# A change to a kernel

A Trainium2 kernel in raw Bass. Each change is traced through the code before it is run; then its result is given, and at the end why.

## The inputs

From the reference program:

~~~python
kernel_name = 'mk_xattn_ffn_d1_seqx_r8_b8fdf1'
~~~

The reference program's inputs, by name, type and shape:

~~~text
x: float32 [64, 64, 128]
ctx_1024: float32 [64, 64, 128]
L0_xattn_Wq: float32 [128, 128]
L0_xattn_bq: float32 [128]
L0_xattn_Wkv: float32 [256, 128]
L0_xattn_bkv: float32 [256]
L0_xattn_q_gamma: float32 [8]
L0_xattn_k_gamma: float32 [8]
L0_ffn_w1: float32 [128, 512]
L0_ffn_b1: float32 [512]
L0_ffn_w2: float32 [512, 128]
L0_ffn_b2: float32 [128]
~~~

## The kernel

This version passes the check below. Parts that the changes do not touch are left out, as marked.

~~~python
from contextlib import ExitStack
import numpy as np
import concourse.bass as bass
from concourse import mybir
F32 = mybir.dt.float32
F16 = mybir.dt.float16
I32 = mybir.dt.int32
ALU = mybir.AluOpType
ACT = mybir.ActivationFunctionType
AX = mybir.AxisListType
P = 128
BATCH, SEQ, DIM = 64, 64, 128
TOKENS = BATCH * SEQ
HEADS, DH = 16, 8
FF = 512
TILES = TOKENS // P
STEPS = TILES // 2
PAIRS = HEADS // 2
ROWS = 32
KT = HEADS * ROWS // P
SIDE = 2 * HEADS * ROWS
K_BASE = SIDE + ROWS
VW = 16
VB = 5
GT = 4
GROUPS = TILES // GT
GTOK = GT * P
CH = FF // P
UNITS = 2
# ... lines 30 to 32 left out
RC = 4 * HEADS + 4
LN_EPS = 1e-5
# ... lines 35 to 38 left out
def xattn_ffn(nc, x_d, ctx_d, wq_d, bq_d, wkv_d, bkv_d, gq_d, gk_d, w1_d, b1_d, w2_d, b2_d, out_d):
    x_tok = x_d.rearrange("b n d -> (b n) d").rearrange("(t p) d -> p t d", p=P)
    c_tok = ctx_d.rearrange("b n d -> (b n) d").rearrange("(t p) d -> p t d", p=P)
# ... lines 42 to 47 stand in the diff
        return not isinstance(n, int) or 0 <= n < count
    ctx = ExitStack()
    with ctx:
        def sb(name, shape, dt=F32):
            return ctx.enter_context(nc.sbuf_tensor(name, shape, dt))
        def ps(name, shape, dt=F32):
            return ctx.enter_context(nc.psum_tensor(name, shape, dt))
        ident = sb("ident", [P, P])
        ident16 = sb("ident16", [P, P], F16)
        pick16 = sb("pick16", [P, P], F16)
        minus_half = sb("minus_half", [P, 4])
        rms_eps = sb("rms_eps", [P, 1])
# ... lines 60 to 64 left out
        wq_c = sb("wq_c", [P, DIM])
        wkv_raw = sb("wkv_raw", [P, 2, DIM])
        wqT = sb("wqT", [P, DIM])
        wqgT = sb("wqgT", [P, DIM])
# ... lines 69 to 74 stand in the diff
        gqk = sb("gqk", [P, DH])
        w1 = sb("w1", [P, FF])
        w1_last = sb("w1_last", [P, FF])
        w2 = sb("w2", [P, CH, DIM])
        B_K, B_2, B_END = 0, DIM, 2 * DIM
        BR = 96
        b_rows = sb("b_rows", [BR, B_END])
        b_rest = sb("b_rest", [BR, B_END])
        b_parts = sb("b_parts", [P, B_END], F16)
        one_row = sb("one_row", [1, P])
        x_all = sb("x_all", [P, TOKENS])
        c_in = [sb(f"c_in{k}", [P, 2, DIM]) for k in range(2)]
        stats = [sb(f"stats{k}", [P, 4, 3]) for k in range(2)]
        stats_guard = sb("stats_guard", [P, 6])
        moments = sb("moments", [P, 1, 2])
        var_eps = sb("var_eps", [P, 4])
        rstd = [sb(f"rstd{k}", [P, 4]) for k in range(2)]
        xn2_all = sb("xn2_all", [P, TOKENS])
        xn = sb("xn", [P, 2, DIM])
        xcT = sb("xcT", [P, 2, 2, P])
        qk_sq = sb("qk_sq", [P, 2, 2, DIM])
        ms = sb("ms", [P, RC])
        ms_ln = sb("ms_ln", [P, RC])
        rms_inv = sb("rms_inv", [P, RC])
        qk_hat = sb("qk_hat", [P, 2, 2, DIM])
        parts = [sb(f"parts{k}", [P, 2 * K_BASE + 32], F16) for k in range(2)]
        def side(buf, which):
            return parts[buf][:, K_BASE * which:K_BASE * which + SIDE]
        def slot(buf, which, n):
            return side(buf, which).rearrange("p (g s d) -> p g s d", s=4, d=DH)[:, :, n, :]
# ... lines 105 to 109 left out
        partsT = [sb(f"partsT{buf}", [P, 2, 2, KT, P], F16) for buf in range(2)]
# ... lines 111 to 114 left out
        den_inv = sb("den_inv", [P, 2 * HEADS])
# ... lines 116 to 118 left out
        minus_max = sb("minus_max", [P, TILES * HEADS], F16)
        row_max = sb("row_max", [P, 4, KT])
# ... lines 121 to 126 stand in the diff
        frac = [sb(f"frac{u}", [P, UW], I32) for u in range(UNITS)]
        g_lo = [sb(f"g_lo{k}", [P, UW]) for k in range(3)]
        y_raw = [sb(f"y_raw{u}", [P, UW]) for u in range(UNITS)]
        act_q = [sb(f"act_q{u}", [P, UW // GTOK, GTOK]) for u in range(UNITS)]
        banks_p = ps("banks_p", [P, 2048])
        bank_in = banks_p[:, 0:512]
        bank_x = banks_p[:, 512:1024]
        bank_qk = banks_p[:, 1024:1536]
        bank_o = banks_p[:, 1536:2048]
        g_hi = banks_p[:, 512:1536]
        qg_k = banks_p[:, 768:1792].rearrange("p (w r) -> p w r", w=2)[:, :, 0:2 * DIM]
        bank_turn = bank_o.bitcast(F16)
# ... lines 139 to 152 stand in the diff
            actq0_used ff_proj ffr_ready y_ready y_stored tail_sum tail_act tail_proj tail_rounded tail_ready""".split()
        S = {n: ctx.enter_context(nc.semaphore(n)) for n in names}
        def wait(eng, name, value):
            if not isinstance(value, int) or value > 0:
                eng.wait_ge(S[name], value)
        def wait_alone(eng, name, value):
            wait(eng, name, value)
            if not isinstance(value, int):
# ... lines 161 to 166 stand in the diff
            with eng.If(bits > SAFE_BITS):
                if before is not None:
# ... lines 169 to 171 left out
                eng.wait_ge(S["g_done"], TILES + 1)
        def tok(step_or_group, tile, tiles_per):
            return bass.ds((step_or_group * tiles_per + tile) * P, P)
        @block.sync
        def _(sp):
            def load_x(s):
                wait(sp, "x_loaded", s * 16)
                sp.dma_start(x_all[:, bass.ds(s * 2 * P, 2 * P)].rearrange("p (t d) -> p t d", t=2),
                             x_tok[:, bass.ds(s * 2, 2), :]).then_inc(S["x_loaded"], 16)
            def load_c(s, par):
                wait(sp, "c_loaded", s * 16)
# ... lines 183 to 191 stand in the diff
            sp.dma_start(b_rows[:, B_2:B_END], b2_d.unsqueeze(0).to_broadcast([BR, DIM])).then_inc(S["b2_loaded"], 16)
            load_x(2)
            load_x(3)
            def guard(t):
                sp.wait_ge(S["g_done"], t + 1)
                sp.dma_start(x_guard[:], x_tok[:, t, :]).then_inc(S["g_loaded"], 16)
                sp.dma_start(c_guard[:], c_tok[:, t, :]).then_inc(S["g_loaded"], 16)
            def turn_parts(s):
                sp.wait_ge(S["hi_ready"], s + 1)
                sp.wait_ge(S["shift_ready"], s + 1)
                sp.wait_ge(S["lo_ready"], s + 1)
                wait(sp, "scores_ready", 4 * (s - 1))
# ... lines 204 to 211 stand in the diff
                if runs(s + 4, STEPS):
                    load_x(s + 4)
                if s == 3:
                    sp.dma_start(w1[:], w1_d).then_inc(S["ffw_loaded"], 16)
                if s == 4:
                    sp.dma_start(w1_last[:], w1_d[DIM - 1:DIM, :].to_broadcast([P, FF])).then_inc(S["ffw_loaded"], 16)
# ... lines 218 to 234 left out
        def _(pool):
# ... lines 236 to 238 left out
            g.affine_select(out=ident[:], in_=ident[:], compare_op=ALU.not_equal, fill=1.0, base=0,
                            pattern=[[-1, P]], channel_multiplier=1).then_inc(S["identity_ready"], 1)
            g.memset(minus_half[:], -0.5).then_inc(S["consts_set"], 1)
            pool.wait_ge(S["consts_set"], 1)
            for k in range(2):
                g.memset(v_blk[k][:], 0.0).then_inc(S["v_cleared"], 1)
            pool.wait_ge(S["v_cleared"], 2)
            pool.wait_ge(S["v_template"], 3)
# ... lines 247 to 254 stand in the diff
                st, rs = stats[i % 2], rstd[i % 2]
                if first:
# ... lines 257 to 285 stand in the diff
                wait(pool, f"parts_t{s % 2}", 32 * (s // 2))
                g.tensor_copy(slot(s % 2, 0, 3)[:, :, 0].rearrange("p (t k i) -> p t k i", t=2, i=4),
                              minus_max[:, s * 2 * HEADS:(s + 1) * 2 * HEADS].rearrange("p (t i k) -> p t k i", t=2, i=4)).then_inc(S["shift_ready"], 1)
            def lows(s):
                wait(pool, "hi_ready", s + 1)
                wait(pool, f"parts_t{s % 2}", 32 * (s // 2))
                g.tensor_tensor(low_slot[s % 2], qk_hat[:].rearrange("p w t (h d) -> p w (t h) d", d=DH), high_slots[s % 2][:, :, :, 0, :],
                                ALU.subtract).then_inc(S["lo_ready"], 1)
            def residual(s):
                wait(pool, "attn_ready", s + 1)
                xs = x_all[:, bass.ds(s * 2 * P, 2 * P)]
                g.tensor_tensor(xs, xs, attn[:], ALU.add).then_inc(S["x1_ready"], 1)
# ... lines 298 to 303 stand in the diff
                if runs(i - 3, STEPS) and i >= STEPS - 2:
                    residual(i - 3)
# ... lines 306 to 325 stand in the diff
                wait(pool, "slope_done", n + 1)
                if gr + 1 < GROUPS:
# ... lines 328 to 330 left out
                g.tensor_tensor(y_raw[u][:], g_lo[n % 3][:], y_raw[u][:], ALU.add).then_inc(S[f"gelu{u}_done"], 1)
            step(STEPS + 1)
            for gr in range(GROUPS - 1):
                f_interpolate(gr, 0)
                if gr == 0:
                    step(STEPS + 2)
                f_interpolate(gr, 1)
            f_interpolate(GROUPS - 1, 0)
        @block.scalar
        def _(act):
# ... lines 341 to 347 stand in the diff
                    act.wait_ge(S["v_template"], 3)
                a.activation(v_blk[k][:].rearrange("p b q h e -> p (b q) (h e)"),
                             v_blank[:].unsqueeze(1).to_broadcast([P, 4 * PAIRS, 2 * VW]), ACT.Copy).then_inc(S["v_blanked"], 1)
            def copy_in(s):
                wait(act, "in_t", s + 1)
                wait(act, "v_proj", s)
                a.activation(xcT[:].rearrange("p a t n -> p (a t n)"), bank_in, ACT.Copy).then_inc(S["in_t_copied"], 1)
            def square(s):
                wait(act, "qk_proj", s + 1)
                wait(act, "ms_ready", s)
                a.activation(qk_sq[:].rearrange("p w t d -> p (w t d)"), bank_qk, ACT.Square).then_inc(S["qk_squared"], 1)
            def rms(s):
                wait(act, "ms_ready", s + 1)
                cols = 4 * HEADS
                if with_rms(s - 2):
                    cols = RC if s >= 5 else RC - 2
                    wait(act, "ln_var", s + 2)
                a.activation(ms_ln[:, 0:cols], ms[:, 0:cols], ACT.Ln, bias=rms_eps[:], scale=1.0 / DH).then_inc(S["ms_logged"], 1)
# ... lines 366 to 372 stand in the diff
                wait(act, "pv_done", s + 1)
                wait(act, "out_back", s)
                a.activation(outT[:].rearrange("p t g n -> p (t g n)"), bank_o, ACT.Copy).then_inc(S["outT_copied"], 1)
# ... lines 376 to 379 left out
            def step(i):
                if runs(i - 1, STEPS):
                    exps(i - 1, 0)
                    exps(i - 1, 1)
                if runs(i + 2, STEPS):
                    copy_in(i + 2)
                if runs(i - 1, STEPS):
                    exps(i - 1, 2)
                if runs(i - 2, STEPS):
                    copy_outT(i - 2)
                if runs(i - 1, STEPS):
                    exps(i - 1, 3)
                if runs(i + 2, STEPS):
# ... lines 393 to 417 stand in the diff
                wait(act, "x2_t", gr + 1)
                wait(act, "h_proj", UNITS * (gr - 1))
                a.activation(x2T[gr % 2][:], bank_in, ACT.Copy, scale=FIX).then_inc(S["x2_t_copied"], 1)
# ... lines 421 to 440 left out
            def unit(stage, n):
                if n < UNITS * GROUPS:
                    stage(n // UNITS, n % UNITS)
# ... lines 444 to 480 left out
        def _(dve):
# ... lines 482 to 499 left out
            for buf in range(2):
                v.memset(slot(buf, 1, 3)[:, :, 0], 1.0).then_inc(S["parts_zeroed"], 1)
            dve.wait_ge(S["pick_set"], 1)
            for part in range(3):
                v.memset(pick16[32 * part:32 * part + 1, :], 1.0).then_inc(S["consts_ready"], 1)
            v.memset(minus_max[:], 0.0).then_inc(S["g_done"], 1)
            def by_token(s):
# ... lines 507 to 518 stand in the diff
                v.tensor_reduce(ms[:, 0:4 * HEADS], qk_sq[:].rearrange("p w t (h d) -> p (w t h) d", d=DH), AX.X, ALU.add).then_inc(S["ms_ready"], 1)
            def normalise(s):
                wait(dve, "rms_ready", s + 1)
# ... lines 522 to 527 left out
            def highs(s):
                wait(dve, "qk_normed", s + 1)
                wait(dve, f"parts_t{s % 2}", 32 * (s // 2))
                hat = qk_hat[:].rearrange("p w t (h d) -> p w (t h) d", d=DH)
                v.tensor_copy(high_slots[s % 2], hat.unsqueeze(3).to_broadcast([P, 2, 2 * HEADS, 2, DH])).then_inc(S["hi_ready"], 1)
            def bias_v(s):
# ... lines 534 to 539 left out
                for half in range(2):
                    rows = slice(64 * half, 64 * half + 64)
# ... lines 542 to 545 left out
            def heads_out(s):
# ... lines 547 to 551 left out
                v.tensor_tensor(attn[:].rearrange("p (c d) -> p c d", d=DH), o[:, :, 0:DH],
                                den_inv[:].unsqueeze(2).to_broadcast([P, 2 * HEADS, DH]), ALU.mult).then_inc(S["attn_ready"], 1)
            def step(i):
                if runs(i + 1, STEPS):
                    normalise(i + 1)
                    highs(i + 1)
                if runs(i - 3, STEPS):
# ... lines 559 to 578 stand in the diff
            for gg in range(2):
                v.tensor_copy(wqT[:].rearrange("p (g f i d) -> p g i f d", g=2, f=2, d=DH)[:, gg],
                              bank_x[:, 64 * gg:64 * gg + 64].rearrange("p (i f d) -> p i f d", f=2, d=DH)).then_inc(S["wq_ready"], 1)
            done = 8
            def setup(instruction, then=True):
                nonlocal done
# ... lines 585 to 605 left out
            v.tensor_reduce(bound_sq[:], gqk_sq[:], AX.X, ALU.max).then_inc(S["bound_sq_ready"], 1)
# ... lines 607 to 613 left out
            for half in range(2):
                rows = slice(64 * half, 64 * half + 64)
                for gg in range(2):
                    setup(v.tensor_copy(bv_rep[rows, :, gg, :], kv[rows, 8 * gg + half:8 * gg + 8:2, :, 1]), then=False)
            dve.wait_ge(S["bk_ready"], 2)
            dve.wait_ge(S["setup_dve"], done)
            def guard(t):
                dve.wait_ge(S["g_loaded"], 2 * 16 * t + 32)
# ... lines 622 to 638 stand in the diff
                                    banks_s[j][:].rearrange("p (i k n) -> p i k n", i=2, n=64)[:, :, 0:KT, :],
                                    AX.X, ALU.max).then_inc(S["g_max"], 1)
                dve.wait_ge(S["g_max"], 2 * t + 2)
                v.tensor_scalar(minus_max[:, bass.ds(t * HEADS, HEADS)], row_max[:].rearrange("p i k -> p (i k)"),
                                -1.0, LOWEST_SHIFT, ALU.mult, ALU.max).then_inc(S["g_done"], 1)
# ... lines 644 to 651 left out
            for stage in range(2, 5):
                bias_parts(slice(0, B_END), stage, "b_ready")
            for i in range(1, STEPS - 2):
                step(i)
                if i == 7:
                    dve.wait_ge(S["ffw_loaded"], 16 * 3)
                    v.tensor_tensor(w1[:], w1[:], w1_last[:], ALU.subtract).then_inc(S["ffn_ready"], 1)
# ... lines 659 to 664 stand in the diff
            def f_segment(gr, u):
                n = UNITS * gr + u
# ... lines 667 to 690 left out
            def f_out(gr):
                wait(dve, "ffr_ready", gr + 1)
                xs = x_all[:, gr * GTOK:(gr + 1) * GTOK]
                v.scalar_tensor_tensor(xs, bank_o, ROUND / FIX, xs, ALU.subtract, ALU.add).then_inc(S["y_ready"], 1)
            def group(gr):
                f_rise(gr, 0)
                f_slope(gr, 0)
                if gr >= 1:
# ... lines 699 to 704 stand in the diff
                if gr == 0:
                    heads_out(STEPS - 1)
# ... lines 707 to 713 left out
                    ln2_statistics(STEPS - 1)
            round_first(0)
# ... lines 716 to 730 stand in the diff
            lo = g_lo[(UNITS * GROUPS - 1) % 3]
            dve.wait_ge(S["slope_done"], UNITS * GROUPS)
            dve.wait_ge(S["ff_proj"], last)
            for c in range(2):
                cols = slice(GTOK * c, GTOK * c + GTOK)
                v.tensor_tensor(y_raw[1][:, cols], lo[:, cols], y_raw[1][:, cols], ALU.add).then_inc(S["tail_sum"], 1)
# ... lines 737 to 741 left out
            for half in range(2):
                dve.wait_ge(S["tail_rounded"], half + 1)
                xs = x_all[:, last * GTOK + 2 * DIM * half:last * GTOK + 2 * DIM * half + 2 * DIM]
                v.scalar_tensor_tensor(xs, banks_s[0][:, GTOK * half:GTOK * half + 2 * DIM], ROUND / FIX, xs,
                                       ALU.subtract, ALU.add).then_inc(S["tail_ready"], 1)
        @block.tensor
        def _(pe):
            t_ = nc.tensor
            pe.wait_ge(S["identity_ready"], 1)
# ... lines 751 to 765 stand in the diff
            def transpose_in(s):
                wait(pe, "c_loaded", (s + 1) * 16)
                wait(pe, "in_t_copied", s)
# ... lines 769 to 799 stand in the diff
                    for half in range(2):
                        w = wvT[:, half, :, :, :].rearrange("p i g d -> p (i g d)")
                        last = t_.matmul(bank_x[64 * half:64 * half + 64, 64 * b:64 * b + 64],
                                         xcT[:, 1, b // 2, 64 * (b % 2):64 * (b % 2) + 64], w, start=True, stop=True)
                last.then_inc(S["v_proj"], 1)
            def scores(s, t):
                wait(pe, f"parts_t{s % 2}", 32 * (s // 2 + 1))
                for i in range(4):
                    if t == 0:
                        wait(pe, "probs_ready", 4 * s + i - 3)
                    rg = slice(ROWS * i, ROWS * i + ROWS)
                    for k in range(KT):
                        half, gg = k % 2, k // 2
                        for b in range(2):
                            cols, c0 = slice(64 * b, 64 * b + 64), (2 * t + gg) * P + 64 * b
                            last = t_.matmul(bank_s(i)[64 * half:64 * half + 64, c0:c0 + 64],
# ... lines 816 to 819 left out
            def times_v(s, t):
# ... lines 821 to 824 left out
                for gg in range(2):
                    for b in range(2):
                        for i in range(4):
                            c0 = (2 * t + gg) * P + 64 * b
                            last = t_.matmul(bank_o[ROWS * i:ROWS * i + ROWS, c0:c0 + 64],
# ... lines 830 to 834 left out
            def out_back(s):
                wait(pe, "outT_copied", s + 1)
                for a in range(4):
                    last = t_.transpose(bank_o[:, P * a:P * a + P], outT[:, a // 2, a % 2, :], ident[:])
                last.then_inc(S["out_back"], 1)
            def step(i):
                for t in range(2):
                    if runs(i - 1, STEPS):
                        scores(i - 1, t)
                if runs(i + 2, STEPS):
                    transpose_in(i + 2)
                for t in range(2):
                    if runs(i - 2, STEPS):
                        times_v(i - 2, t)
                if runs(i + 2, STEPS):
# ... lines 850 to 876 stand in the diff
                    rg = slice(ROWS * i, ROWS * i + ROWS)
# ... lines 878 to 888 stand in the diff
                if gr == 0:
                    pe.wait_ge(S["in_t_copied"], STEPS)
                wait(pe, "x2_t_copied", gr)
                for t in range(GT):
                    last = t_.transpose(bank_in[:, P * t:P * t + P], xn2_all[:, (GT * gr + t) * P:(GT * gr + t + 1) * P], ident[:])
                last.then_inc(S["x2_t"], 1)
            def hidden(gr, u):
# ... lines 896 to 898 left out
                for c in range(CH // UNITS):
                    f0 = P * (CH // UNITS * u + c)
                    last = t_.matmul(banks_s[u][:, GTOK * c:GTOK * (c + 1)], w1[:, f0:f0 + P], x2T[gr % 2][:], start=True, stop=True)
                last.then_inc(S["h_proj"], 1)
            def down(gr, u):
# ... lines 904 to 910 left out
                for t in range(GT):
                    out = bank_o[:, DIM * t:DIM * t + DIM]
                    for c in range(CH // UNITS):
                        last = t_.matmul(out, act_q[u][:, c, P * t:P * t + P], w2[:, CH // UNITS * u + c, :],
# ... lines 915 to 1002 left out
~~~

## The check

Each version is built for the chip and then run in the instruction-level simulator with its race detector on. The run must end, and the outputs must be finite and agree with the reference within bounds. A version can fail by a data race, a semaphore race, a deadlock, NaN or inf, wrong values, a read of memory that it has not written, or a refusal by the build. The simulator fills memory that was never written with NaN and refuses most reads of bytes that still belong to an earlier tile. The race detector takes semaphore waits and drains, with what follows from them, as order. Queue order serves between TensorE's matmuls and transposes, except in the row-tile case below; on another engine it does not order a compute instruction's write after an earlier compute instruction's read, whatever the distance. It also counts as data races, when nothing orders them, two engines on one PSUM bank and 32-partition quadrant, reads included; two matmuls from different row tiles of one tiling mode into one bank and quadrant; and two Pool instructions in which different Q7 cores both read or both write the same 16 partitions, the cores being counted from each operand's start partition. A wait on an engine's compute instruction covers its earlier compute instructions. Most reads of SBUF or PSUM bytes last written under another tensor's name are refused, padding included.

## Change 1, to the kernel above

~~~diff
--- before.py
+++ after.py
@@ -42,6 +42,8 @@
     out_tok = out_d.rearrange("b n d -> (b n) d").rearrange("(t p) d -> p t d", p=P)
     wkv_v = wkv_d.rearrange("(c p) i -> p c i", p=P)
     w2_v = w2_d.rearrange("(c p) d -> p c d", p=P)
+    def powers(i):
+        return i + 4 if i < 1 else i + 4 - (STEPS - 3)
     def with_rms(i):
         return 1 <= i <= STEPS - 3
     def runs(n, count):
@@ -69,6 +71,8 @@
         wkT = sb("wkT", [P, HEADS, DH])
         wvT = sb("wvT", [P, 2, 4, 2, DH])
         bkv_rep = sb("bkv_rep", [P, 2 * DIM])
+        bkv_row = sb("bkv_row", [1, 2 * DIM])
+        bk_row = sb("bk_row", [1, DIM])
         bv_rep = sb("bv_rep", [P, 4, 2, DH])
         gq_rep = sb("gq_rep", [P, DH])
         gk_rep = sb("gk_rep", [P, DH])
@@ -121,6 +125,16 @@
         x_guard = sb("x_guard", [P, DIM])
         c_guard = sb("c_guard", [P, DIM])
         xn_guard = sb("xn_guard", [P, 1, DIM])
+        g_var_eps = sb("g_var_eps", [P, 1])
+        g_rstd = sb("g_rstd", [P, 1])
+        g_xcT = sb("g_xcT", [P, 2, P])
+        g_sq = sb("g_sq", [P, 2, DIM])
+        g_ms = sb("g_ms", [P, 2 * HEADS])
+        g_ms_ln = sb("g_ms_ln", [P, 2 * HEADS])
+        g_rms_inv = sb("g_rms_inv", [P, 2 * HEADS])
+        g_hat = sb("g_hat", [P, 2, DIM])
+        g_parts = sb("g_parts", [P, 2, SIDE // 2], F16)
+        g_partsT = sb("g_partsT", [P, 2, KT, P], F16)
         x2T = [sb(f"x2T{k}", [P, GTOK]) for k in range(2)]
         hz = [sb(f"hz{u}", [P, UW]) for u in range(UNITS)]
         seg0 = [sb(f"seg0{u}", [P, UW]) for u in range(UNITS)]
@@ -139,14 +153,17 @@
         banks_s = [ps(f"banks_s{t}", [P, 1024]) for t in range(2)]
         def bank_s(i):
             return banks_s[i // 2][:, 512 * (i % 2):512 * (i % 2 + 1)]
-        names = """wq_loaded wkv_loaded bq_loaded gammas_loaded bkv_loaded b2_loaded ffw_loaded b1_loaded identity_set identity_ready consts_set consts_ready
-            pick_set one_set b_zeroed v_template v_cleared v_ones v_blanked parts_zeroed parts_cleared wq_centred wq_transposed wkv_transposed wq_ready wqg_ready w_ready setup_dve
-            gqk_ready bk_ready b_ready ffn_ready
-            x_loaded c_loaded c_free ln_stats ln_var ln_rstd xn_ready
+        g_in = bank_s(0)[:, 256:512]
+        g_q = bank_s(1)[:, 256:384]
+        g_qk = bank_s(2)[:, 256:512]
+        names = """wq_loaded wkv_loaded bq_loaded gammas_loaded bkv_row_loaded bkv_loaded b2_loaded ffw_loaded b1_loaded identity_set identity_ready consts_set consts_ready
+            pick_set one_set b_zeroed v_template v_cleared v_ones v_blanked parts_zeroed g_cleared wq_centred wq_transposed wkv_transposed wq_ready wqg_ready w_ready w_ready_act setup_dve
+            gqk_ready bk_row_ready bk_ready b_ready ffn_ready
+            x_loaded c_loaded c_free ln_stats ln_var ln_rstd xn_centred xn_first xn_ready
             in_t in_t_copied qk_proj qk_squared ms_ready ms_logged rms_ready qk_normed
             hi_ready shift_ready lo_ready parts_t0 parts_t1 scores_ready probs_ready v_proj v_evac
             pv_done outT_copied out_back den_ready attn_ready x1_ready
-            bound_sq_ready g_done g_loaded g_stats g_moments g_var g_rstd g_xn g_in_t g_in_copied
+            bound_sq_ready g_done g_loaded g_stats g_moments g_var g_rstd g_centred g_xn g_in_t g_in_copied
             g_qk g_squared g_ms g_logged g_rms g_normed  g_high g_parts_t g_parts_copied g_scores g_max
             ln2_stats xn2_ready x2_t x2_t_copied hz_first h_proj hz_ready
             seg_ready frac_ready glo_ready ghi_ready rise_ready slope_done gelu0_done gelu1_done actq0_ready actq1_ready
@@ -161,6 +178,8 @@
                 eng.nop(nofuse=True)
         block = ctx.enter_context(nc.Block())
         SAFE_BITS = int(np.float32((SAFE_SCORE / DH) ** 2).view(np.int32))
+        def kvT(gg):
+            return (bank_qk, bank_o)[gg][:, 0:DIM].rearrange("p (h d e) -> p h d e", d=DH, e=2)
         def guarded(eng, tile_stages, before=None):
             eng.wait_ge(S["bound_sq_ready"], 1)
             bits = eng.value_load(bound_sq[0:1, 0:1].bitcast(I32))
@@ -183,9 +202,9 @@
                 wait(sp, "c_free", s * 16 if not isinstance(s, int) or s > 1 else 0)
                 sp.dma_start(c_in[par][:], c_tok[:, bass.ds(s * 2, 2), :]).then_inc(S["c_loaded"], 16)
             load_x(0)
+            sp.dma_start(wq_c[:, DIM - 1:DIM], bq_d.unsqueeze(1)).then_inc(S["bq_loaded"], 16)
             load_c(0, 0)
-            for dst, src in ((gq_rep[:], gq_d), (gk_rep[:], gk_d)):
-                sp.dma_start(dst, src.unsqueeze(0).to_broadcast([P, DH])).then_inc(S["gammas_loaded"], 16)
+            sp.dma_start(bkv_row[:], bkv_d.unsqueeze(0)).then_inc(S["bkv_row_loaded"], 16)
             sp.dma_start(bkv_rep[:], bkv_d.unsqueeze(0).to_broadcast([P, 2 * DIM])).then_inc(S["bkv_loaded"], 16)
             load_x(1)
             load_c(1, 1)
@@ -204,8 +223,8 @@
                 for which in range(2):
                     sp.dma_start_transpose(partsT[s % 2][:, which, :, :, :].rearrange("p t k n -> p (t k) n"),
                                            side(s % 2, which)).then_inc(S[f"parts_t{s % 2}"], 16)
+            load_c(2, 0)
             guarded(sp, guard)
-            load_c(2, 0)
             for s in range(STEPS):
                 if runs(s + 3, STEPS):
                     load_c(s + 3, (s + 1) % 2)
@@ -247,8 +266,16 @@
             for k in range(2):
                 g.tensor_copy(v_blk[k][:].rearrange("p b q h e -> p (b q) h e")[:, :, :, DH],
                               v_blank[:].rearrange("p (h e) -> p h e", e=VW)[:, :, DH].unsqueeze(1).to_broadcast([P, 4 * PAIRS, 2])).then_inc(S["v_ones"], 1)
-            def unit(out, x, mean, by, done):
-                g.tensor_scalar(out[:, 0:DIM - 1], x[:, 0:DIM - 1], mean, by, ALU.subtract, ALU.mult).then_inc(S[done], 1)
+            def centre(out, x, mean, n, done):
+                return g.tensor_tensor(out[:, :, 0:DIM - 1], x.rearrange("p (t d) -> p t d", t=n)[:, :, 0:DIM - 1],
+                                       mean.to_broadcast([P, n, DIM - 1]), ALU.subtract).then_inc(S[done], 1)
+            def scale(out, by, n, done):
+                return g.tensor_tensor(out[:, :, 0:DIM - 1], out[:, :, 0:DIM - 1],
+                                       by.unsqueeze(2).to_broadcast([P, n, DIM - 1]), ALU.mult).then_inc(S[done], 1)
+            def centre_x(s):
+                wait(pool, "ln_stats", s + 1)
+                wait(pool, "in_t", s)
+                centre(xn[:], x_all[:, s * 2 * P:(s + 1) * 2 * P], stats[(s - 3) % 2][:, 0:2, 1:2], 2, "xn_centred")
             def norms(i):
                 first, second = runs(i + 3, STEPS), runs(i - 3, STEPS)
                 cols = slice(0 if first else 2, 4 if second else 2)
@@ -257,29 +284,23 @@
                     wait(pool, "ln_stats", i + 4)
                 if second:
                     wait(pool, "ln2_stats", i - 2)
-                wait(pool, "xn_ready", 2 * min(i + 2, STEPS))
+                wait(pool, "xn_ready", min(i + 2, STEPS - 1))
                 wait(pool, "xn2_ready", 2 * (i - 4))
                 if with_rms(i):
                     rs = rms_inv[:, 4 * HEADS:RC]
                     wait(pool, "ms_logged", i + 2)
                     g.tensor_scalar(ms[:, 4 * HEADS + cols.start:4 * HEADS + cols.stop], st[:, cols, 2], DH / DIM, DH * (LN_EPS - RMS_EPS),
                                     ALU.mult, ALU.add).then_inc(S["ln_var"], 1)
-                    if first:
-                        wait(pool, "in_t", i + 3)
                     pool.wait_ge(S["rms_ready"], i + 3)
                 else:
                     g.tensor_scalar(var_eps[:, cols], st[:, cols, 2], 1.0 / DIM, LN_EPS, ALU.mult, ALU.add).then_inc(S["ln_var"], 1)
                     pool.wait_ge(S["ln_var"], i + 4)
                     g.tensor_tensor(rs[:, cols], var_eps[:, cols], minus_half[:, cols], ALU.pow).then_inc(S["ln_rstd"], 1)
-                    if first:
-                        wait(pool, "in_t", i + 3)
-                    pool.wait_ge(S["ln_rstd"], i + 4 if i < 1 else i + 4 - (STEPS - 3))
-                for t in range(2):
-                    if first:
-                        unit(xn[:, t, :], x_all[:, tok(i + 3, t, 2)], st[:, t, 1:2], rs[:, t:t + 1], "xn_ready")
-                for t in range(2):
-                    if second:
-                        unit(xn2_all[:, tok(i - 3, t, 2)], x_all[:, tok(i - 3, t, 2)], st[:, 2 + t, 1:2], rs[:, 2 + t:3 + t], "xn2_ready")
+                    if first and i > -3:
+                        pool.wait_ge(S["ln_rstd"], powers(i))
+                if first and i > -3:
+                    pool.wait_ge(S["xn_centred"], i + 3)
+                    scale(xn[:], rs[:, 0:2], 2, "xn_ready")
             def shift(s):
                 if s == 0:
                     pool.wait_ge(S["parts_zeroed"], 6)
@@ -298,6 +319,8 @@
             def step(i):
                 if runs(i - 3, STEPS) and i < STEPS - 2:
                     residual(i - 3)
+                if runs(i + 3, STEPS) and i > -3:
+                    centre_x(i + 3)
                 if runs(i + 1, STEPS):
                     shift(i + 1)
                     lows(i + 1)
@@ -306,20 +329,20 @@
                 norms(i)
             step(-3)
             g.tensor_copy(ident16[:], ident[:]).then_inc(S["consts_ready"], 1)
+            step(-2)
             def clear_parts():
-                pool.wait_ge(S["parts_zeroed"], 6)
-                g.memset(parts[0][:], 0.0).then_inc(S["parts_cleared"], 1)
-                pool.wait_ge(S["parts_cleared"], 1)
-                g.memset(slot(0, 1, 3)[:, :, 0], 1.0).then_inc(S["parts_cleared"], 1)
+                g.memset(g_parts[:], 0.0).then_inc(S["g_cleared"], 1)
             def guard(t):
                 wait_alone(pool, "g_moments", t + 1)
-                g.tensor_scalar(var_eps[:, 0:1], moments[:, :, 1], 1.0, LN_EPS, ALU.mult, ALU.add).then_inc(S["g_var"], 1)
+                g.tensor_scalar(g_var_eps[:], moments[:, :, 1], 1.0, LN_EPS, ALU.mult, ALU.add).then_inc(S["g_var"], 1)
+                centre(xn_guard[:], x_guard[:], moments[:, :, 0:1], 1, "g_centred")
                 pool.wait_ge(S["g_var"], t + 1)
-                g.tensor_tensor(rstd[0][:, 0:1], var_eps[:, 0:1], minus_half[:, 0:1], ALU.pow).then_inc(S["g_rstd"], 1)
-                wait_alone(pool, "g_rstd", t + 1)
-                unit(xn_guard[:, 0, :], x_guard[:], moments[:, 0, 0:1], rstd[0][:, 0:1], "g_xn")
+                g.tensor_tensor(g_rstd[:], g_var_eps[:], minus_half[:, 0:1], ALU.pow).then_inc(S["g_rstd"], 1)
+                pool.wait_ge(S["g_centred"], t + 1)
+                pool.wait_ge(S["g_rstd"], t + 1)
+                scale(xn_guard[:], g_rstd[:], 1, "g_xn")
             guarded(pool, guard, clear_parts)
-            for i in range(-2, STEPS + 1):
+            for i in range(-1, STEPS + 1):
                 step(i)
             def f_interpolate(gr, u):
                 n = UNITS * gr + u
@@ -341,7 +364,8 @@
             a = nc.scalar
             act.dma_start(wkv_raw[:], wkv_v).then_inc(S["wkv_loaded"], 16)
             act.dma_start(wq_raw[:], wq_d).then_inc(S["wq_loaded"], 16)
-            act.dma_start(wq_c[:, DIM - 1:DIM], bq_d.unsqueeze(1)).then_inc(S["bq_loaded"], 16)
+            for dst, src in ((gq_rep[:], gq_d), (gk_rep[:], gk_d)):
+                act.dma_start(dst, src.unsqueeze(0).to_broadcast([P, DH])).then_inc(S["gammas_loaded"], 16)
             a.preload_act_table_set("natural_log_exp_and_others")
             def blank_v(k):
                 if k == 2:
@@ -366,7 +390,7 @@
                 wait(act, "ms_logged", s + 1)
                 wait(act, "qk_normed", s)
                 if with_rms(s - 2):
-                    wait(act, "xn_ready", 2 * min(s + 1, STEPS))
+                    wait(act, "xn_ready", min(s, STEPS - 1))
                     wait(act, "xn2_ready", 2 * (s - 5))
                 a.activation(rms_inv[:, 0:cols], ms_ln[:, 0:cols], ACT.Exp, scale=-0.5).then_inc(S["rms_ready"], 1)
             def copy_outT(s):
@@ -393,25 +417,35 @@
                     square(i + 2)
                 if runs(i + 2, STEPS):
                     rms(i + 2)
-            act.wait_ge(S["setup_dve"], 5)
-            for k in range(2, 4):
-                blank_v(k)
+            blank_v(2)
+            act.wait_ge(S["wkv_transposed"], 1)
+            for half in range(2):
+                a.activation(wkT[:, 8 + 4 * half:12 + 4 * half, :], kvT(1)[:, half::2, :, 0], ACT.Copy).then_inc(S["w_ready_act"], 1)
+                a.activation(wvT[:, half, :, 1, :], kvT(1)[:, half::2, :, 1], ACT.Copy).then_inc(S["w_ready_act"], 1)
             def guard(t):
                 act.wait_ge(S["g_in_t"], t + 1)
-                a.activation(xcT[:, :, 0, :], bank_in[:, 0:2 * P].rearrange("p (a n) -> p a n", a=2), ACT.Copy).then_inc(S["g_in_copied"], 1)
+                a.activation(g_xcT[:].rearrange("p a n -> p (a n)"), g_in, ACT.Copy).then_inc(S["g_in_copied"], 1)
                 act.wait_ge(S["g_qk"], t + 1)
-                a.activation(qk_sq[:, 0, :, :], bank_qk.rearrange("p (w r) -> p w r", w=2)[:, :, 0:DIM], ACT.Square).then_inc(S["g_squared"], 1)
+                a.activation(g_sq[:, 0, :], g_q, ACT.Square).then_inc(S["g_squared"], 1)
+                a.activation(g_sq[:, 1, :], g_qk[:, DIM:2 * DIM], ACT.Square).then_inc(S["g_squared"], 1)
                 act.wait_ge(S["g_ms"], t + 1)
-                a.activation(ms_ln[:, 0:2 * HEADS], ms[:, 0:2 * HEADS], ACT.Ln, bias=rms_eps[:], scale=1.0 / DH).then_inc(S["g_logged"], 1)
+                a.activation(g_ms_ln[:], g_ms[:], ACT.Ln, bias=rms_eps[:], scale=1.0 / DH).then_inc(S["g_logged"], 1)
                 act.wait_ge(S["g_logged"], t + 1)
-                a.activation(rms_inv[:, 0:2 * HEADS], ms_ln[:, 0:2 * HEADS], ACT.Exp, scale=-0.5).then_inc(S["g_rms"], 1)
+                a.activation(g_rms_inv[:], g_ms_ln[:], ACT.Exp, scale=-0.5).then_inc(S["g_rms"], 1)
                 act.wait_ge(S["g_parts_t"], t + 1)
-                a.activation(partsT[0][:, :, 0, :, :].rearrange("p w k n -> p w (k n)"), bank_turn.rearrange("p (w r) -> p w r", w=2), ACT.Copy).then_inc(S["g_parts_copied"], 1)
+                a.activation(g_partsT[:].rearrange("p w k n -> p w (k n)"), bank_turn.rearrange("p (w r) -> p w r", w=2), ACT.Copy).then_inc(S["g_parts_copied"], 1)
+            act.wait_ge(S["setup_dve"], 5)
+            copy_in(0)
             guarded(act, guard)
-            copy_in(0)
-            blank_v(4)
             square(0)
             rms(0)
+            blank_v(3)
+            copy_in(1)
+            blank_v(4)
+            square(1)
+            rms(1)
+            for i in range(0, STEPS - 2):
+                step(i)
             for i in range(-1, STEPS - 2):
                 step(i)
             def copy_x2(gr):
@@ -507,12 +541,23 @@
                 return x_all[:, bass.ds(s * 2 * P, 2 * P)].rearrange("p (t d) -> p d t", t=2)
             def ln_statistics(s):
                 wait(dve, "x_loaded", (s + 1) * 16)
-                wait(dve, "xn_ready", 2 * (s - 1))
+                wait(dve, "xn_ready", s - 2)
                 v.bn_stats(stats[(s - 3) % 2][:, 0:2, :].rearrange("p t e -> p (t e)"), by_token(s)).then_inc(S["ln_stats"], 1)
             def ln2_statistics(s):
                 wait(dve, "x1_ready", s + 1)
                 wait(dve, "xn2_ready", 2 * (s - 1))
                 v.bn_stats(stats[(s + 3) % 2][:, 2:4, :].rearrange("p t e -> p (t e)"), by_token(s)).then_inc(S["ln2_stats"], 1)
+            def norm_x2(s):
+                if with_rms(s + 3):
+                    wait(dve, "rms_ready", s + 6)
+                    rs = rms_inv[:, 4 * HEADS:RC]
+                else:
+                    wait(dve, "ln_rstd", powers(s + 3))
+                    rs = rstd[(s + 3) % 2]
+                st = stats[(s + 3) % 2]
+                for t in range(2):
+                    v.tensor_scalar(xn2_all[:, tok(s, t, 2)][:, 0:DIM - 1], x_all[:, tok(s, t, 2)][:, 0:DIM - 1], st[:, 2 + t, 1:2], rs[:, 2 + t:3 + t],
+                                    ALU.subtract, ALU.mult).then_inc(S["xn2_ready"], 1)
             def mean_square(s):
                 wait(dve, "qk_squared", s + 1)
                 wait(dve, "ms_logged", s)
@@ -559,20 +604,29 @@
                     ln2_statistics(i - 3)
                 if runs(i + 4, STEPS):
                     ln_statistics(i + 4)
+                if runs(i - 4, STEPS):
+                    norm_x2(i - 4)
                 if runs(i + 2, STEPS):
                     mean_square(i + 2)
                     bias_v(i + 2)
                 if runs(i - 2, STEPS) and i < STEPS - 3:
                     heads_out(i - 2)
+            ln_statistics(0)
             dve.wait_ge(S["wq_loaded"], 16)
             v.tensor_scalar(wq_c[:, 0:DIM - 1], wq_raw[:, 0:DIM - 1], wq_raw[:, DIM - 1:DIM], None, ALU.subtract).then_inc(S["wq_centred"], 1)
-            ln_statistics(0)
+            dve.wait_ge(S["bkv_row_loaded"], 16)
+            row = bkv_row[:].rearrange("p (h d e) -> p h d e", d=DH, e=2)
+            for gg in range(2):
+                v.tensor_copy(bk_row[:, 64 * gg:64 * gg + 64].rearrange("p (f i d) -> p f i d", f=2, d=DH),
+                              row[:, 8 * gg:8 * gg + 8, :, 0].rearrange("p (i f) d -> p f i d", f=2)).then_inc(S["bk_row_ready"], 1)
             dve.wait_ge(S["wkv_transposed"], 1)
-            for gg in range(2):
-                kvT = bank_qk[:, DIM + DIM * gg:2 * DIM + DIM * gg].rearrange("p (h d e) -> p h d e", d=DH, e=2)
-                for half in range(2):
-                    v.tensor_copy(wkT[:, 8 * gg + 4 * half:8 * gg + 4 * half + 4, :], kvT[:, half::2, :, 0]).then_inc(S["w_ready"], 1)
-                    v.tensor_copy(wvT[:, half, :, gg, :], kvT[:, half::2, :, 1]).then_inc(S["w_ready"], 1)
+            for half in range(2):
+                v.tensor_copy(wkT[:, 4 * half:4 * half + 4, :], kvT(0)[:, half::2, :, 0]).then_inc(S["w_ready"], 1)
+                v.tensor_copy(wvT[:, half, :, 0, :], kvT(0)[:, half::2, :, 1]).then_inc(S["w_ready"], 1)
+            dve.wait_ge(S["ln_rstd"], 1)
+            for t in range(2):
+                v.tensor_scalar(xn[:, t, 0:DIM - 1], x_all[:, P * t:P * t + DIM - 1], stats[1][:, t, 1:2], rstd[1][:, t:t + 1],
+                                ALU.subtract, ALU.mult).then_inc(S["xn_first"], 1)
             dve.wait_ge(S["gammas_loaded"], 32)
             v.scalar_tensor_tensor(gqk[:], gq_rep[:], float(DH) ** -0.5, gk_rep[:], ALU.mult, ALU.mult).then_inc(S["gqk_ready"], 1)
             dve.wait_ge(S["wq_transposed"], 1)
@@ -622,17 +676,16 @@
                 v.bn_stats(stats_guard[:], x_guard[:]).then_inc(S["g_stats"], 1)
                 wait_alone(dve, "g_stats", t + 1)
                 v.bn_aggr(moments[:, 0, :], stats_guard[:]).then_inc(S["g_moments"], 1)
-                dve.wait_ge(S["g_squared"], t + 1)
-                v.tensor_reduce(ms[:, 0:2 * HEADS], qk_sq[:, 0, :, :].rearrange("p q (h d) -> p (q h) d", d=DH), AX.X, ALU.add).then_inc(S["g_ms"], 1)
+                dve.wait_ge(S["g_squared"], 2 * t + 2)
+                v.tensor_reduce(g_ms[:], g_sq[:].rearrange("p q (h d) -> p (q h) d", d=DH), AX.X, ALU.add).then_inc(S["g_ms"], 1)
                 dve.wait_ge(S["g_rms"], t + 1)
-                hat = qk_hat[:, 0, :, :].rearrange("p t (h d) -> p (t h) d", d=DH)
-                v.tensor_tensor(qk_hat[:, 0, :, :].rearrange("p t (h d) -> p t h d", d=DH),
-                                qg_k[:, :, 0:DIM].rearrange("p w (e d) -> p w e d", d=DH),
-                                rms_inv[:, 0:2 * HEADS].rearrange("p (w e) -> p w e", w=2).unsqueeze(3).to_broadcast([P, 2, HEADS, DH]), ALU.mult).then_inc(S["g_normed"], 1)
+                v.tensor_tensor(g_hat[:].rearrange("p t (h d) -> p (t h) d", d=DH), g_qk.rearrange("p (e d) -> p e d", d=DH),
+                                g_rms_inv[:].unsqueeze(2).to_broadcast([P, 2 * HEADS, DH]), ALU.mult).then_inc(S["g_normed"], 1)
                 dve.wait_ge(S["g_normed"], t + 1)
-                dve.wait_ge(S["parts_cleared"], 2)
+                dve.wait_ge(S["g_cleared"], 1)
                 for which in range(2):
-                    v.tensor_copy(slot(0, which, 1)[:, 0:HEADS, :], hat[:, HEADS * which:HEADS * which + HEADS, :]).then_inc(S["g_high"], 1)
+                    v.tensor_copy(g_parts[:, which, :].rearrange("p (g s d) -> p g s d", s=4, d=DH)[:, :, 1, :],
+                                  g_hat[:, which, :].rearrange("p (h d) -> p h d", d=DH)).then_inc(S["g_high"], 1)
                 dve.wait_ge(S["g_scores"], t + 1)
                 for j in range(2):
                     v.tensor_reduce(row_max[:, 2 * j:2 * j + 2, :],
@@ -659,6 +712,7 @@
             normalise(STEPS - 1)
             highs(STEPS - 1)
             heads_out(STEPS - 5)
+            norm_x2(STEPS - 6)
             def round_first(u):
                 dve.wait_ge(S["h_proj"], u + 1)
                 v.tensor_scalar(hz[u][:], g_hi, ROUND, None, ALU.add).then_inc(S["hz_first"], 1)
@@ -699,6 +753,8 @@
                     f_round(gr - 1, 1)
                 if gr + 1 < GROUPS:
                     f_segment(gr + 1, 0)
+                    if 1 <= gr <= 2:
+                        norm_x2(STEPS - 3 + gr)
                     f_fraction(gr + 1, 0)
                 f_rise(gr, 1)
                 f_slope(gr, 1)
@@ -716,15 +772,18 @@
             ln2_statistics(STEPS - 5)
             f_segment(0, 0)
             f_fraction(0, 0)
+            norm_x2(STEPS - 5)
             heads_out(STEPS - 4)
             ln2_statistics(STEPS - 4)
             round_first(1)
             f_segment(0, 1)
             f_fraction(0, 1)
+            norm_x2(STEPS - 4)
             heads_out(STEPS - 3)
             ln2_statistics(STEPS - 3)
             heads_out(STEPS - 2)
             ln2_statistics(STEPS - 2)
+            norm_x2(STEPS - 3)
             for gr in range(GROUPS):
                 group(gr)
             last = GROUPS - 1
@@ -751,15 +810,14 @@
             def warm(times):
                 for _ in range(times):
                     t_.matmul(banks_s[1][:, 0:512], ident[:], ident[:].unsqueeze(1).to_broadcast([P, 4, P]), start=True, stop=True)
-            warm(1)
+            warm(2)
             pe.wait_ge(S["wkv_loaded"], 16)
             for c in range(2):
-                last = t_.transpose(bank_qk[:, DIM * (c + 1):DIM * (c + 2)], wkv_raw[:, c, :], ident[:])
+                last = t_.transpose((bank_qk, bank_o)[c][:, 0:DIM], wkv_raw[:, c, :], ident[:])
             last.then_inc(S["wkv_transposed"], 1)
             pe.wait_ge(S["wq_centred"], 1)
             pe.wait_ge(S["bq_loaded"], 16)
             t_.transpose(bank_x[:, 0:DIM], wq_c[:], ident[:]).then_inc(S["wq_transposed"], 1)
-            warm(1)
             def bias(bank, b0, width, times):
                 t_.matmul(bank.rearrange("p (t d) -> p t d", t=times), pick16[:],
                           b_parts[:, b0:b0 + width].unsqueeze(1).to_broadcast([P, times, width]), start=True, stop=False)
@@ -769,31 +827,41 @@
                 for t in range(2):
                     last = t_.transpose(bank_in[:, P * (2 + t):P * (3 + t)], c_in[s % 2][:, t, :], ident[:])
                 last.then_inc(S["c_free"], 32 if s == 0 else 16)
-                wait(pe, "xn_ready", 2 * (s + 1))
+                if s == 0:
+                    pe.wait_ge(S["xn_first"], 2)
+                else:
+                    wait(pe, "xn_ready", s)
                 for t in range(2):
                     last = t_.transpose(bank_in[:, P * t:P * t + P], xn[:, t, :], ident[:])
                 last.then_inc(S["in_t"], 1)
+            def early_bias():
+                pe.wait_ge(S["one_set"], 1)
+                pe.wait_ge(S["bk_row_ready"], 2)
+                t_.matmul(bank_qk[:, 2 * DIM:4 * DIM].rearrange("p (t d) -> p t d", t=2), one_row[:],
+                          bk_row[:].unsqueeze(1).to_broadcast([1, 2, DIM]), start=True, stop=False)
             def project(s):
                 wait(pe, "qk_normed", s)
                 wait(pe, "v_evac", 2 * s)
+                if s == 0:
+                    pe.wait_ge(S["w_ready"], 4)
+                    pe.wait_ge(S["w_ready_act"], 4)
+                if s == 3:
+                    pe.wait_ge(S["b_ready"], 1)
+                if s < 3:
+                    early_bias()
+                else:
+                    bias(bank_qk[:, 2 * DIM:4 * DIM], B_K, DIM, 2)
                 wait(pe, "in_t_copied", s + 1)
                 for t in range(2):
-                    t_.matmul(bank_qk[:, DIM * t:DIM * (t + 1)], xcT[:, 0, t, :], wqT[:], start=True, stop=True)
-                early = s < 3
-                if s == 3:
-                    pe.wait_ge(S["b_ready"], 1)
-                if not early:
-                    bias(bank_qk[:, 2 * DIM:4 * DIM], B_K, DIM, 2)
+                    t_.matmul(bank_qk[:, DIM * (2 + t):DIM * (3 + t)], xcT[:, 1, t, :], wkT[:].rearrange("p h d -> p (h d)"),
+                              start=False, stop=(t == 1))
+                if s == 0:
+                    pe.wait_ge(S["wq_ready"], 2)
                 for t in range(2):
-                    last = t_.matmul(bank_qk[:, DIM * (2 + t):DIM * (3 + t)], xcT[:, 1, t, :], wkT[:].rearrange("p h d -> p (h d)"),
-                                     start=(early and t == 0), stop=(not early and t == 1))
-                if early:
-                    if s == 0:
-                        pe.wait_ge(S["one_set"], 1)
-                        pe.wait_ge(S["bk_ready"], 2)
-                    last = t_.matmul(bank_qk[:, 2 * DIM:4 * DIM].rearrange("p (t d) -> p t d", t=2), one_row[:],
-                                     b_rows[0:1, B_K:B_K + DIM].unsqueeze(1).to_broadcast([1, 2, DIM]), start=False, stop=True)
+                    last = t_.matmul(bank_qk[:, DIM * t:DIM * (t + 1)], xcT[:, 0, t, :], wqT[:], start=True, stop=True)
                 last.then_inc(S["qk_proj"], 1)
+                if s == 0:
+                    pe.wait_ge(S["wqg_ready"], 1)
                 for t in range(2):
                     t_.matmul(bank_x[:, DIM * (2 + t):DIM * (3 + t)], xcT[:, 0, t, :], wqgT[:], start=True, stop=True)
                 for b in range(4):
@@ -850,27 +918,20 @@
                     project(i + 2)
                 if runs(i - 2, STEPS):
                     out_back(i - 2)
-            pe.wait_ge(S["wq_ready"], 2)
-            pe.wait_ge(S["wqg_ready"], 1)
-            pe.wait_ge(S["w_ready"], 8)
-            pe.wait_ge(S["consts_ready"], 4)
             def guard(t):
                 pe.wait_ge(S["g_xn"], t + 1)
-                t_.transpose(bank_in[:, 0:P], xn_guard[:, 0, :], ident[:])
-                t_.transpose(bank_in[:, P:2 * P], c_guard[:], ident[:]).then_inc(S["g_in_t"], 1)
-                pe.wait_ge(S["one_set"], 1)
-                pe.wait_ge(S["bk_ready"], 2)
+                t_.transpose(g_in[:, 0:P], xn_guard[:, 0, :], ident[:])
+                t_.transpose(g_in[:, P:2 * P], c_guard[:], ident[:]).then_inc(S["g_in_t"], 1)
                 pe.wait_ge(S["g_in_copied"], t + 1)
-                t_.matmul(bank_qk[:, 0:DIM], xcT[:, 0, 0, :], wqT[:], start=True, stop=True)
-                t_.matmul(bank_qk[:, 2 * DIM:3 * DIM], xcT[:, 1, 0, :], wkT[:].rearrange("p h d -> p (h d)"), start=True, stop=False)
-                t_.matmul(bank_qk[:, 2 * DIM:3 * DIM], one_row[:], b_rows[0:1, B_K:B_K + DIM], start=False, stop=True)
-                t_.matmul(bank_x[:, 2 * DIM:3 * DIM], xcT[:, 0, 0, :], wqgT[:], start=True, stop=True).then_inc(S["g_qk"], 1)
+                t_.matmul(g_q, g_xcT[:, 0, :], wqT[:], start=True, stop=True)
+                t_.matmul(g_qk[:, 0:DIM], g_xcT[:, 0, :], wqgT[:], start=True, stop=True)
+                t_.matmul(g_qk[:, DIM:2 * DIM], one_row[:], bk_row[:], start=True, stop=False)
+                t_.matmul(g_qk[:, DIM:2 * DIM], g_xcT[:, 1, :], wkT[:].rearrange("p h d -> p (h d)"), start=False, stop=True).then_inc(S["g_qk"], 1)
                 pe.wait_ge(S["g_high"], 2 * t + 2)
                 for which in range(2):
-                    rows = side(0, which)
                     for k in range(KT):
                         c0 = (which * KT + k) * P
-                        last = t_.transpose(bank_turn[:, c0:c0 + P], rows[:, P * k:P * k + P], ident16[:])
+                        last = t_.transpose(bank_turn[:, c0:c0 + P], g_parts[:, which, P * k:P * k + P], ident16[:])
                 last.then_inc(S["g_parts_t"], 1)
                 pe.wait_ge(S["g_parts_copied"], t + 1)
                 for i in range(4):
@@ -878,11 +939,16 @@
                     for k in range(KT):
                         for b in range(2):
                             cols = slice(64 * b, 64 * b + 64)
-                            last = t_.matmul(bank_s(i)[cols, 64 * k:64 * k + 64], partsT[0][rg, 0, 0, k, cols], partsT[0][rg, 1, 0, k, cols],
+                            last = t_.matmul(bank_s(i)[cols, 64 * k:64 * k + 64], g_partsT[rg, 0, k, cols], g_partsT[rg, 1, k, cols],
                                              start=True, stop=True, tile_position=(ROWS * i, 64 * b))
                 last.then_inc(S["g_scores"], 1)
+            transpose_in(0)
+            project(0)
+            transpose_in(1)
+            pe.wait_ge(S["consts_ready"], 4)
             guarded(pe, guard)
-            for i in range(-2, STEPS - 2):
+            project(1)
+            for i in range(0, STEPS - 2):
                 step(i)
             def transpose_x2(gr):
                 wait(pe, "xn2_ready", 4 * (gr + 1))
~~~

### Trace

1. The diff, in order.
- `powers(i)` is added, with tiles `bkv_row`, `bk_row`, `g_var_eps`, `g_rstd`, `g_xcT`, `g_sq`, `g_ms`, `g_ms_ln`, `g_rms_inv`, `g_hat`, `g_parts`, `g_partsT`.
- PSUM views `g_in`, `g_q`, `g_qk` are placed in `banks_s`. Semaphores `bkv_row_loaded`, `bk_row_ready`, `g_cleared`, `w_ready_act`, `xn_centred`, `xn_first`, `g_centred` are added.
- `kvT(gg)` puts the transposed kv weights in `bank_qk` and `bank_o`.
- SP: `bq` moves here, the gammas move to ACT, a `bkv_row` load is added, and `load_c(2, 0)` goes before the guard.
- Pool: `unit` becomes `centre` and `scale`, `centre_x` is added, `norms` loses the second normalisation, and `step(-2)` goes before the guard.
- ACT: half of the kv copies come here, the guard uses its own buffers, `copy_in(0)` moves before the guard, 1 is peeled, and a loop `range(0, STEPS - 2)` is added.
- DVE: `norm_x2`, `bk_row` and the first `xn` are added, and half of the kv copies stay; the guard uses its own buffers.
- PE: weight transposes go into two banks, the k bias comes first, and steps 0 and 1 are peeled around the guard, followed by `range(0, STEPS - 2)`.

2. SP and the bias row. `bkv_row` is written under its own name and DVE waits `bkv_row_loaded` 16. `bk_row` is written by two copies, each incrementing `bk_row_ready`, and `early_bias` waits for 2. The matmul with `one_row` has K=1, both operands starting at partition 0. This closes on `pe.wait_ge(S["bk_row_ready"], 2)`. ACT now issues the two gamma loads, 32 in all, and DVE waits 32.

3. Weight transposes. Do DVE and ACT read one bank at once? `kvT(0)` is in `bank_qk` and `kvT(1)` in `bank_o`, which are different banks. DVE increments `w_ready` 4 times and ACT increments `w_ready_act` 4 times. PE's first later write to `bank_qk` is `early_bias` in `project(0)`, after both waits for 4. The guard's `bank_turn` writes in `bank_o` also follow `project(0)`. Closed.

4. Group flags in `bank_qk`. `early_bias` with start=True covers columns 256 to 511, then the k matmuls accumulate with start=False. The q matmuls with start=True come later and clear the bank's bits. The Trainium skill's PSUM page says that bits are cleared, not data, and the k group has already finished. The sums stand. In the guard, `g_qk[:, 0:DIM]` is started first, then the second half is started and accumulated; no later matmul adds to the first half. Closed.

5. First `xn`. Pool `step(-3)` uses `stats[1]` and `rstd[1]` and raises `ln_rstd` to 1. DVE waits 1 and reads `stats[1]` and `rstd[1]`, giving `xn_first` 2. PE `transpose_in(0)` waits 2. Pool `centre_x(1)` waits `in_t` 1, so `xn` is not overwritten early. `scale` follows `xn_centred` 1 at i=-2. `transpose_in(1)` waits `xn_ready` 1, which that scale gives. For a middle i=5, `scale` is for tile pair 8, `xn_centred` 8, and `xn_ready` reaches 8, matching `transpose_in(8)`. Counts agree.

6. `norm_x2(s)`. For s=0, `with_rms(3)` holds and `rms_ready` 6 is the rms of pair 5, whose Ln waits `ln_var` 7 from Pool at i=3. That agrees. For s=11, `powers(14)` is 14+4-13=5: three powers at i=-3,-2,-1, one at 0, one at 14. That agrees. The ACT wait `xn2_ready` 2*(s-5) protects `rms_inv`.

7. ACT's main sequence. With TILES = 32, STEPS is 16. The resulting text is `square(0)`, `rms(0)`, `blank_v(3)`, `copy_in(1)`, `blank_v(4)`, `square(1)`, `rms(1)`, then
`for i in range(0, STEPS - 2): step(i)`
and then, as an unmarked context line,
`for i in range(-1, STEPS - 2): step(i)`.
Is the old loop really kept? The hunk header says 25 old and 35 new lines; counting the new side with both loops gives 35. It is kept.

8. First loop by hand. i=0: `copy_in(2)`, `square(2)`, `rms(2)`; the `exps(-1, …)` calls do not run. i=7: `exps(6, …)`, `copy_in(9)`, `copy_outT(5)`. i=13: `exps(12, …)`, `copy_in(15)`, `copy_outT(11)`, `square(15)`, `rms(15)`. All 16 pairs are now copied in; `in_t_copied` is 16, `qk_squared` is 16. This matches PE's sequence alone.

9. Second loop. i=-1: `copy_in(1)` waits `in_t` 2 and `v_proj` 1, both long met, and writes all of `xcT` from `bank_in`. What orders that against `project(15)`? ACT's latest knowledge of PE comes through `qk_proj` 16 in `square(15)` and `ms_ready` 16 in `rms(15)`. After `last.then_inc(S["qk_proj"], 1)` PE still issues matmuls with `xcT[:, 0, t, :]` against `wqgT` and with `xcT[:, 1, b // 2, …]` for v, ending in `v_proj` 16. ACT never waits for that 16 before the stray write. It is an SBUF write by ACT against a read by PE with nothing between.

10. More of the same. The stray `copy_in(1)` reads `bank_in`. PE's `transpose_x2(0)` writes `bank_in` after `pe.wait_ge(S["in_t_copied"], STEPS)`, already met by the first loop's 16; it does not wait for the stray read. Then `rms(1)` waits only for `ms_ready` 2, `ms_logged` 2 and `qk_normed` 1 and rewrites `rms_inv[:, 0:cols]`, while DVE's `normalise(15)`, released by `rms_ready` 16, reads it. No wait for `qk_normed` 16 intervenes.

11. Could a hang come first? The repeated waits have old, smaller thresholds, so ACT runs on. Later stray `exps` would raise `probs_ready` early and corrupt values, but only after the accesses of step 9. The increments come from the same engine as before, so a semaphore race is not the leading reading. Nothing in the duplicate is an illegal operand.

12. Guard buffers. `g_in`, `g_q` and `g_qk` lie in three different banks, each read after its PE increment. `g_sq` is filled by two squares and DVE waits 2t+2. Nothing there fails earlier.

13. Weighing. The duplicated ACT loop is certain on every schedule. Its first stray instruction writes `xcT` unordered with PE's v projection of pair 15, and further unordered accesses to `rms_inv` and `bank_in` follow. A data race is the forecast; wrong values would be the consequence if the detector were silent.

Verdict before the run: it fails with a data race (chance of passing: 3 in 100).

### Result

The version failed with a data race.

~~~text
PsumBankConflict: PSUM bank conflict (core 0): Activation READ(banks_p) and the earlier PE WRITE(banks_p) both use PSUM bank 0, partitions 0-31, and nothing orders them: the earlier instruction is PE instruction #1577 and engine Activation is only synchronized with PE instructions through #1559.
Prior Instruction I-4466 :  PE Matmult out=[dt.float32@banks_p_set+384:[[2048, 128], [1, 128]]] in=[dt.float32@ident_set:[[128, 128], [1, 128]], dt.float32@xn2_all_set+384:[[4096, 128], [1, 128]]] start_tensor_calc=True stop_tensor_calc=True is_transpose=True tile_size=(128, 128) tile_position=(0, 0)  update:S[x2_t]++1
Current Instruction I-1120 : ACT Activation wait:S[v_proj]>=1 out=[dt.float32@xcT_set:[[512, 128], [1, 512]]] in=[dt.float32@banks_p_set:[[2048, 128], [1, 512]], 0, 1, 0] func=ActivationFunctionType.Copy  update:S[in_t_copied]++1
~~~

## Trying a fix

Steps 7 and 10 found it: the kept old loop's `copy_in(1)` is I-1120, with wait `v_proj` >= 1, reading bank 0 against I-4466 (PE #1577), the `x2_t` transpose of `transpose_x2(0)`. ACT is synchronized with PE only through #1559. The repair must remove that loop.

~~~diff
--- before.py
+++ after.py
@@ -446,6 +446,4 @@
             rms(1)
             for i in range(0, STEPS - 2):
-                step(i)
-            for i in range(-1, STEPS - 2):
                 step(i)
             def copy_x2(gr):
~~~

With the old loop gone, ACT handles pairs 0 and 1 in the peeled calls and pairs 2 to 15 in `range(0, STEPS - 2)`, so `in_t_copied` ends at 16 and PE's wait for `STEPS` covers every read of `bank_in`. No instruction is added and no threshold moves. The remaining risk is a fault that the stray loop hid, in the second normalisation on DVE or the feed-forward tail; the traced counts there agree. Chance of passing: 88 in 100.

The patched version passed the check.

The pass confirms the cure in the simulator and leaves the change whole; the patched version was not run on a chip. Nothing is given up, since `copy_in`, `square` and `rms` of pair 1 are already issued by the peeled calls, and steps 0 to 13 by the loop that stays. In the forecast, "every read of `bank_in`" is too wide: `copy_x2` reads it too, and `wait(pe, "x2_t_copied", gr)` orders those reads. Its "traced counts" cover only the second normalisation (step 6); the trace counts nothing in the feed-forward tail, and much of that code is left out.

## Why change 1 failed

The rule that decides comes from the check: two engines that touch one PSUM bank and quadrant with nothing ordering them are a data race, reads included. Before the change, `copy_in(0)` and the single loop from -1 issued one `copy_in` per pair, so the wait for `in_t_copied` at `STEPS` came after the last of them. A chip would be harmed too: the Trainium skill's PSUM page gives a hardware error and wrong data if the two overlap (not run).

The trace in hindsight. The forecast of a data race was right. Step 7 decided it by finding both loops, and step 10 named the reported pair. Steps 9 and 13 put the unordered write of `xcT` first; that hazard comes from the same stray call and stands in the code, but the message names the bank instead. The hazards on `xcT` and `rms_inv` need the second loop, so the patched version lacks them. Step 11's early `probs_ready` rests on the left-out body of `exps`. The pass bears out the trace's counts outside the guard, in the simulator only. It bears out step 12 only if the guard ran, which depends on `bits > SAFE_BITS`.

To carry over. When first trips are peeled out of an engine's loop, list every call that engine now makes and match the count with its partner engine's. A repeated call whose thresholds were met long ago passes its waits at once and orders nothing against the partner's later work.
